# A change to a kernel

A Trainium2 kernel in raw Bass for eight cores. Each change is traced through the code before it is run; then its result is given, and at the end why.

## The inputs

From the reference program:

~~~python
kernel_name = 'mk_prb_d2_jaxref_1024_93e422'
~~~

The reference program's inputs, by name, type and shape, before any split over the cores:

~~~text
L0_attn_x: float32 [8, 2048, 1024]
L0_attn_Wq: float32 [64, 1024]
L0_attn_Wk: float32 [64, 1024]
L0_attn_Wv: float32 [64, 1024]
L0_ffn_Wg: float32 [1024, 8]
L0_ffn_A: float32 [8, 1024, 16]
L0_ffn_B: float32 [8, 16, 1024]
L1_attn_Wq: float32 [1024, 512]
L1_attn_Wk: float32 [1024, 512]
L1_attn_Wv: float32 [1024, 1024]
L1_attn_Wgk1: float32 [1024, 16]
L1_attn_Wgk2: float32 [16, 512]
L1_attn_bgk2: float32 [512]
L1_attn_Wg: float32 [1024, 1024]
L1_attn_gnw: float32 [64]
L1_attn_Wo: float32 [1024, 1024]
L1_ffn_gate_w: float32 [8, 1024]
L1_ffn_gate_b: float32 [8]
L1_ffn_rms_w: float32 [8]
L1_ffn_w1: float32 [8, 1024, 2048]
L1_ffn_b1: float32 [8, 2048]
L1_ffn_w2: float32 [8, 2048, 1024]
L1_ffn_b2: float32 [8, 1024]
~~~

## The kernel

This version passes the check below. Parts that the changes do not touch are left out, as marked.

~~~python
import numpy as np
import concourse.bass as bass
import concourse.mybir as mybir
from concourse.bass_utils import run_bass_kernel_spmd
F32 = mybir.dt.float32
BF16 = mybir.dt.bfloat16
I32 = mybir.dt.int32
AF = mybir.ActivationFunctionType
ALU = mybir.AluOpType
AX = mybir.AxisListType
NCORE = 8
T = 2048
D = 1024
F32EPS = float(np.finfo(np.float32).eps)
RSCALE = float(32.0 ** -0.5)
MAGIC = 1597463007.0
NT = 4
NCH = 16
NC = 128
NG = 8
LSLOT = 6
G0SLOT = 72
GSLOT = 96
PROD = ((6, 2), (0, 0), (3, 4), (4, 5), (2, 3), (5, 1), (1, 6))
ORDER = (("a", 0), ("p", 5), ("p", 6), ("a", 1), ("p", 0), ("p", 1), ("a", 2), ("p", 2), ("p", 3), ("a", 3), ("p", 4))
TURN = (("p", 5), ("p", 6), ("p", 0), ("p", 1), ("p", 2), ("p", 3), ("p", 4), ("a", 0), ("a", 1), ("a", 2), ("a", 3))
POINTS = (("a", 0), ("a", 1), ("a", 2), ("a", 3), ("p", 1), ("p", 3), ("p", 4), ("p", 6))
def turns(c):
    return c % 32 == 0 and 0 < c < NC
def order(c):
    return TURN if turns(c) else ORDER
def chunk_of(c, kind, n):
    k = c if kind == "a" else (c - 1 if n < 5 else c - 2)
    return k if 0 <= k < NC else None
def split_units(c, ev):
    if c + 1 >= NC:
        return ()
    if turns(c):
        return {("a", 1): (0,), ("a", 2): (1,), ("a", 3): (2, 3)}.get(ev, ())
    return {("p", 6): (0,), ("p", 1): (1,), ("p", 3): (2,), ("p", 4): (3,)}.get(ev, ())
def cast_pair(c, ev):
    if c >= NC:
        return None
    return ({("a", 1): 0, ("a", 3): 1} if turns(c) else {("p", 0): 0, ("p", 4): 1}).get(ev)
def prep_core_inputs(inputs, c):
    f = np.float32
    ac = np.ascontiguousarray
    a = lambda n: np.asarray(inputs[n]).astype(f, copy=False)
    d = {}
    d["x"] = ac(a("L0_attn_x")[c])
    fold = lambda w: ac(w.reshape(8, 128, w.shape[1]).transpose(1, 0, 2).reshape(128, 8 * w.shape[1]))
    d["wqk"] = fold(np.concatenate([a("L0_attn_Wq").T, a("L0_attn_Wk").T, a("L0_attn_Wq").T], axis=1))
    d["wvg"] = fold(np.concatenate([a("L0_attn_Wv").T, a("L0_ffn_Wg")], axis=1))
    d["aall"] = fold(a("L0_ffn_A").transpose(1, 0, 2).reshape(1024, 128))
    d["ball"] = ac(a("L0_ffn_B").reshape(128, 1024))
# ... lines 56 to 69 left out
    d["gnwc"] = ac(np.tile(a("L1_attn_gnw"), 2).reshape(128, 1))
# ... lines 71 to 82 left out
def build_program():
    nc = bass.Bass("TRN2", target_bir_lowering=False, dynamic_dma_scratch_size=2048)
    ein = lambda n, s: nc.dram_tensor(n, s, F32, kind="ExternalInput").ap()
    scr = lambda n, s, dt: nc.dram_tensor(n, s, dt, kind="Internal").ap()
# ... lines 87 to 97 left out
    out = nc.dram_tensor("out", [T, D], F32, kind="ExternalOutput").ap()
# ... lines 99 to 104 left out
    BASE = 2176
    KB = 1024
    def place(name, off, shape, dt=F32):
        return nc.alloc_sbuf_tensor_at(name, shape, dt, offset=BASE + off)
    def pack(start, *specs):
        tiles, off = [], start
        for name, shape, dt, size in specs:
            tiles.append(place(name, off, shape, dt))
            off += shape[1] * size
        return tiles
# ... lines 115 to 118 left out
    FB = 13056
    XH, XL = pack(FB, ("XH", [128, 4096], BF16, 2), ("XL", [128, 4096], BF16, 2))
    W1H, W1L = pack(FB + 16 * KB, ("W1H", [128, 4096], BF16, 2), ("W1L", [128, 4096], BF16, 2))
    STG, = pack(FB + 32 * KB, ("STG", [128, 2048], F32, 4))
    HCH, HCL = pack(FB + 40 * KB, ("HCH", [128, 7168], BF16, 2), ("HCL", [128, 7168], BF16, 2))
    ACC, = pack(FB + 68 * KB, ("ACC", [128, 7168], F32, 4))
    HF, = pack(FB + 96 * KB, ("HF", [128, 2048], F32, 4))
    W2R, = pack(FB + 104 * KB, ("W2R", [128, 6144], BF16, 2))
    PIN, PT = pack(FB + 116 * KB, ("PIN", [128, 1536], F32, 4), ("PT", [128, 1024], F32, 4))
    PO, = pack(FB + 126 * KB, ("PO", [128, 3584], BF16, 2))
    XNTM, = pack(FB + 133 * KB, ("XNTM", [128, 2048], F32, 4))
    ATT, = pack(FB + 141 * KB, ("ATT", [128, 1024], F32, 4))
    HME, CWB, CWX, VTIL = pack(FB + 8 * KB, ("HME", [128, 512], F32, 4), ("CWB", [128, 512], F32, 4),
                               ("CWX", [128, 512], F32, 4), ("VTIL", [128, 128], F32, 4))
    ZER, = pack(FB + 15 * KB, ("ZER", [64, 128], F32, 4))
    XNF0, = pack(FB + 40 * KB, ("XNF0", [128, 8192], F32, 4))
    STRIP, = pack(FB + 40 * KB, ("STRIP", [128, 4096], F32, 4))
    OT, = pack(FB + 40 * KB, ("OT", [128, 1024], F32, 4))
    WQK, AALL, BALL = pack(FB + 72 * KB, ("WQK", [128, 1536], F32, 4), ("AALL", [128, 1024], F32, 4),
# ... lines 138 to 141 left out
    XB = FB + 145 * KB
    SF0, = pack(FB + 68 * KB, ("SF0", [128, 4096], F32, 4))
    X, = pack(XB, ("X", [128, 16384], F32, 4))
    SF, SH, SL = pack(XB, ("SF", [128, 2048], F32, 4), ("SH", [128, 2048], BF16, 2),
# ... lines 146 to 152 left out
    OGF, = pack(XB + 16 * KB, ("OGF", [128, 2048], F32, 4))
    ps = nc.alloc_psum_tensor("ps", [128, 4096], F32)
    def view(t, col, dims, p0=0, n=128):
        w = t.shape[1]
        return bass.AP(t, p0 * w + col, [[w, n]] + dims)
    def bank(b, a=0, z=512):
        return ps[:, b * 512 + a: b * 512 + z]
    def sm(a, z):
        return SM[:, a:z]
    RMSW = (0, 8)
    NORMG = (8, 24)
    GNWC = (24, 25)
    GZB = (25, 26)
    DEC = (26, 34)
    RSO = (34, 66)
    SQO = (66, 98)
    TMO = (98, 130)
    LG = (130, 162)
    EG = (162, 194)
    MX8 = (194, 226)
    LNA, LNY, LNT = (226, 230), (230, 234), (234, 238)
    MV = (238, 246)
    BNS = (246, 294)
    M21, RDN = (294, 298), (298, 302)
    SMX, SSM, SRC = (302, 308), (308, 312), (312, 314)
    GA, GY, GT = (226, 228), (230, 232), (234, 236)
    sem = lambda n: nc.alloc_semaphore(n)
    sems = lambda n, k: [nc.alloc_semaphore(f"{n}{i}") for i in range(k)]
# ... lines 181 to 192 left out
    hme_rdy, lora_mm, lora_add = sem("hme_rdy"), sem("lora_mm"), sem("lora_add")
    s_mm, max_rdy, s_exp, vtil_rdy, av_mm, att_rdy = (sem("s_mm"), sem("max_rdy"), sem("s_exp"),
                                                      sem("vtil_rdy"), sem("av_mm"), sem("att_rdy"))
    ot_rdy, ott_mm = sem("ot_rdy"), sem("ott_mm")
    x1_rdy, xnx_rdy, xl_rdy = sem("x1_rdy"), sem("xnx_rdy"), sem("xl_rdy")
# ... lines 198 to 207 left out
    ogt_mm, ogf_rdy, xa_add = sem("ogt_mm"), sem("ogf_rdy"), sem("xa_add")
    def prep_load(e, m):
        cp, p, h = m // 8, m % 8 // 4, m % 4
        if m >= 3:
            e.wait_ge(p_lo, m - 2)
        for b, place0 in ((0, 2), (1, 0)):
            e.dma_start(out=view(PIN, (m % 3) * 512 + place0 * 128, [[128, 2], [1, 128]]),
                        in_=bass.AP(w2_d.tensor, (4 * cp + 2 * p + b) * 131072 + h * 128,
                                    [[1024, 128], [512, 2], [1, 128]])).then_inc(pf_in[m % 3], 16)
    def prep_store(e, m):
        cp, p, h = m // 8, m % 8 // 4, m % 4
        e.wait_ge(p_lo, m + 1)
        e.dma_start(out=bass.AP(w2c_d.tensor, cp * 7 * 262144 + p * 1024 + h * 256,
                                [[2048, 128], [262144, 7], [1, 256]]),
                    in_=view(PO, (m % 2) * 1792, [[256, 7], [1, 256]])).then_inc(p_out[m % 2], 16)
    def prep_task(sp):
        return 16 + sp
    units = []
    for c in range(NC + 2):
        for kind, n in order(c):
            k = chunk_of(c, kind, n)
            if k is not None:
                units += [("a", k, n, 0)] if kind == "a" else [("p", k, n, 0), ("p", k, n, 1)]
    place_of = {u: r for r, u in enumerate(units)}
    def fbank(kind, k, n, q=0):
        return place_of[(kind, k, n, q)] % 4
    def bank_free(t, kind, k, n, q=0):
        r = place_of[(kind, k, n, q)] - 4
        if r < 0:
            return
        pk, pc, pn, pq = units[r]
        if pk == "a":
            t.wait_ge(h_act, 4 * pc + pn + 1)
        else:
            t.wait_ge(y_acc, 14 * pc + 2 * pn + pq + 1)
    def slab_src(idx):
        k = idx % 64
        if k < 8:
            return wq1[k * 128:(k + 1) * 128, :]
        if k < 16:
            return wk1[(k - 8) * 128:(k - 7) * 128, :]
        w = (wv1, wg1, wo1)[(k - 16) // 16]
        dh, dc = ((k - 16) % 16) // 8, (k - 16) % 8
        return w[dc * 128:(dc + 1) * 128, dh * 512:(dh + 1) * 512]
    KQ, KE, KK, KV, KGLA, KG, KOT, KO = 2, 12, 14, 22, 38, 54, 71, 74
    def slab_slot(k):
        if k < 8:
            return KQ + k
        if k < 16:
            return KK + k - 8
        if k < 32:
            return KV + k - 16
        if k < 48:
            return KG + k - 32
        return KO + k - 48
    slab_of_slot = {slab_slot(k): k for k in range(64)}
    with nc.Block() as blk:
        @blk.sync
        def _(e):
# ... lines 267 to 276 left out
            for dst, src in ((TRI, tri_d), (HMASK, hmask_d), (SEG, seg_d), (B1S, b1c_d), (GZ, gz_d),
                             (WGK2B, wgk2b_d), (sm(*RMSW), rmswt_d), (sm(*GNWC), gnwc_d),
                             (SM[0:64, GZB[0]:GZB[1]], gzb_d)):
                e.dma_start(out=dst[:] if dst in (TRI, HMASK, SEG, B1S, GZ, WGK2B) else dst,
                            in_=src[:]).then_inc(c_in, 16)
            def stage_load(n):
                if n >= 2:
                    e.wait_ge(w_lo, n - 1)
                e.dma_start(out=STG[:, (n % 2) * 1024:(n % 2 + 1) * 1024], in_=w1_d[n % 128]).then_inc(stage_in[n % 2], 16)
            prep_load(e, 0)
            for n in range(2):
                stage_load(n)
            prep_load(e, 1)
            prep_load(e, 2)
            for m in range(3, 16):
                prep_store(e, m - 3)
                prep_load(e, m)
            for n in range(2, 6):
                stage_load(n)
            for ci in range(4):
                e.wait_ge(x1_rdy, ci + 1)
                e.dma_start(out=x1_d[ci * 128:(ci + 1) * 128, :],
                            in_=X[:, ci * 1024:(ci + 1) * 1024]).then_inc(x1a_out, 16)
            for ci in range(4):
                e.wait_ge(xnx_rdy, ci + 1)
                e.dma_start(out=xnf_d[ci * 128:(ci + 1) * 128, :],
                            in_=SF0[:, ci * 1024:(ci + 1) * 1024]).then_inc(sf0_out, 16)
            def group_loads(s):
                g, k = (s - G0SLOT) // GSLOT, (s - G0SLOT) % GSLOT
                if g >= NG or s < G0SLOT:
                    return
                if s == G0SLOT:
                    e.wait_ge(x1b_out, 192)
                    e.wait_ge(st_out[0], 288)
                    e.wait_ge(st_out[1], 288)
                    e.wait_ge(sf0_out, 64)
                    e.dma_start(out=XNF.ap().rearrange("p (a b) -> p a b", b=1024),
                                in_=xnf_d[0:256, :].rearrange("(a p) b -> p a b", p=128)).then_inc(xnf_in, 16)
                    for idx in range(3):
                        e.dma_start(out=SLAB[:, idx * 512:(idx + 1) * 512],
                                    in_=slab_src(idx)).then_inc(slab_in[idx], 16)
                if k in slab_of_slot:
                    idx = g * 64 + slab_of_slot[k] + 3
                    if idx < NG * 64:
                        if idx >= 4:
                            e.wait_ge(slab_mm, idx - 3)
                        e.dma_start(out=SLAB[:, (idx % 4) * 512:(idx % 4 + 1) * 512],
                                    in_=slab_src(idx)).then_inc(slab_in[idx % 4], 16)
                if k == KG + 16 and g + 1 < NG:
                    e.wait_ge(slab_mm, g * 64 + 48)
                    e.dma_start(out=XNF.ap().rearrange("p (a b) -> p a b", b=1024),
                                in_=xnf_d[(g + 1) * 256:(g + 2) * 256, :].rearrange("(a p) b -> p a b", p=128)
                                ).then_inc(xnf_in, 16)
                if k == KOT + 2:
                    e.wait_ge(ogt_mm, 2 * g + 2)
                    e.dma_start(out=OB.ap().rearrange("p (a b) -> p a b", b=1024),
                                in_=x1_d[g * 256:(g + 1) * 256, :].rearrange("(a p) b -> p a b", p=128)
                                ).then_inc(xab_in, 16)
                if k == KO + 16:
                    e.wait_ge(xa_add, 2 * g + 2)
                    e.dma_start(out=xa_d[g * 256:(g + 1) * 256, :].rearrange("(a p) b -> p a b", p=128),
                                in_=OB.ap().rearrange("p (a b) -> p a b", b=1024)).then_inc(xa_out, 16)
            def ln1_stores(s):
                if s % LSLOT == 4 and s < 12 * LSLOT:
                    ci = 4 + s // LSLOT
                    rows = slice(ci * 128, (ci + 1) * 128)
                    p = ci % 2
                    e.wait_ge(x1_rdy, ci + 1)
                    e.dma_start(out=x1_d[rows, :], in_=X[:, ci * 1024:(ci + 1) * 1024]).then_inc(x1b_out, 16)
                    e.wait_ge(xnx_rdy, ci + 1)
                    e.dma_start(out=xnf_d[rows, :], in_=SF[:, p * 1024:(p + 1) * 1024]).then_inc(st_out[p], 16)
                    e.dma_start(out=xh_d[rows, :], in_=SH[:, p * 1024:(p + 1) * 1024]).then_inc(st_out[p], 16)
                    e.wait_ge(xl_rdy, ci + 1)
                    e.dma_start(out=xl_d[rows, :], in_=SL[:, p * 1024:(p + 1) * 1024]).then_inc(st_out[p], 16)
            def w2_load(pr):
                if not 0 <= pr < 7 * NC:
                    return
                cp, i = (pr // 7) % 32, pr % 7
                if pr >= 3:
                    e.wait_ge(y_mm, 2 * (pr - 2))
                if pr < 224:
                    e.wait_ge(p_out[0], 64 * (cp + 1))
                    e.wait_ge(p_out[1], 64 * (cp + 1))
                k = cp * 7 + PROD[i][1]
                e.dma_start(out=W2R[:, (pr % 3) * 2048:(pr % 3 + 1) * 2048],
                            in_=w2c_d[k * 128:(k + 1) * 128, :]).then_inc(w2r_in[pr % 3], 16)
            def xa_load(tt, tc):
                r0 = tt * 512 + tc * 128
                if tt or tc >= 2:
                    e.wait_ge(o_out[tc % 2], 16 * (2 * tt + tc // 2))
                e.dma_start(out=XNTM[:, (tc % 2) * 1024:(tc % 2 + 1) * 1024],
                            in_=xa_d[r0:r0 + 128, :]).then_inc(xar_in[tc % 2], 16)
            def out_store(tt, tc):
                r0 = tt * 512 + tc * 128
                e.wait_ge(o_fin, tt * 4 + tc + 1)
                e.dma_start(out=out[r0:r0 + 128, :],
                            in_=XNTM[:, (tc % 2) * 1024:(tc % 2 + 1) * 1024]).then_inc(o_out[tc % 2], 16)
            def split_load(n):
                if n + 2 < 4 * NC:
                    stage_load(n + 2)
            def prep_point(sp):
                m = prep_task(sp)
                if m - 3 < 256:
                    prep_store(e, m - 3)
                if m < 256:
                    prep_load(e, m)
            for c in range(NC + 2):
                closing = c % 32 == 1 and c > 1
                point = 8 * c
                for x, (kind, n) in enumerate(order(c)):
                    k = chunk_of(c, kind, n)
                    if kind == "p":
                        pr = 7 * (c - 1 if n < 5 else c - 2) + n
                        w2_load(pr + 2)
                    if x == 0 and c:
                        for u in (2, 3) if turns(c - 1) else (3,):
                            split_load(4 * c + u)
                    if kind == "a" and c + 1 < NC and n >= (2 if turns(c) else 1):
                        split_load(4 * (c + 1) + n - (2 if turns(c) else 1))
                    if turns(c) and x == 0:
                        e.wait_ge(h_mm, 4 * c)
                        for dst, src in ((XH, xh_d), (XL, xl_d)):
                            e.dma_start(out=dst.ap().rearrange("p (a b) -> p a b", b=1024),
                                        in_=src[c // 32 * 512:(c // 32 + 1) * 512, :].rearrange("(a p) b -> p a b", p=128)
                                        ).then_inc(xhl_in, 16)
                    if c % 32 == 0 and c and x == 10:
                        tt = c // 32 - 1
                        e.wait_ge(xa_out, 16 * (2 * tt + 2))
# ... lines 405 to 417 left out
                    if (kind, n) in POINTS:
                        group_loads(point)
                        prep_point(point)
                        ln1_stores(point)
                        point += 1
            e.wait_ge(o_out[0], 128)
            e.wait_ge(o_out[1], 128)
        @blk.gpsimd
        def _(q):
            def low(m):
                q.wait_ge(p_hi, m + 1)
                for src, k, n in ((PIN[:, (m % 3) * 512:(m % 3) * 512 + 384], 0, 3),
                                  (PT[:, (m % 2) * 512:(m % 2) * 512 + 512], 3, 4)):
                    o = (m % 2) * 1792 + k * 256
                    op = q.tensor_tensor(view(PO, o + 128, [[256, n], [1, 128]]),
                                         src.rearrange("p (a b) -> p a b", b=128),
                                         view(PO, o, [[256, n], [1, 128]]), ALU.subtract)
                op.then_inc(p_lo, 1)
            for m in range(256):
                if m == 90:
                    q.wait_ge(x1b_out, 192)
                    q.wait_ge(st_out[0], 288)
                    q.wait_ge(st_out[1], 288)
                    q.memset(QBD[:], 0.0)
                    q.memset(HS[:], 0.0).then_inc(qz_rdy, 1)
                b21, b22, b11, b12 = (PIN[:, (m % 3) * 512 + k * 128:(m % 3) * 512 + (k + 1) * 128] for k in range(4))
                t1, t2, t3, t4 = (PT[:, (m % 2) * 512 + k * 128:(m % 2) * 512 + (k + 1) * 128] for k in range(4))
                q.drain()
                q.wait_ge(pf_in[m % 3], 32 * (m // 3 + 1))
# ... lines 447 to 455 left out
        def pe_transposes(t, ci):
            b0 = 4 + 2 * (ci % 2)
            for dc in range(8):
                mm = t.transpose(ps[:, b0 * 512 + dc * 128: b0 * 512 + dc * 128 + 128],
                                 XNTM[:, (ci % 2) * 1024 + dc * 128:(ci % 2) * 1024 + dc * 128 + 128], EYE[:])
            mm.then_inc(tr_mm, 1)
        def pe_layer0(t):
            t.wait_ge(eye_in, 32)
            t.wait_ge(one_rdy, 1)
            for dh in range(2):
                mm = t.matmul(bank(dh), ONES8[:], B2T[:, dh * 512:(dh + 1) * 512], start=True, stop=True)
            mm.then_inc(b2_mm, 1)
            for ci in range(4):
# ... lines 469 to 474 left out
            for tt in range(4):
                xb = (tt % 2) * 4096
                t.wait_ge(xnf0_rdy, 4 * tt + 4)
                t.wait_ge(vg_rd, tt) if tt else None
                for ch in range(4):
                    for dc in range(8):
# ... lines 481 to 510 left out
                for u in range(8):
# ... lines 512 to 514 left out
                    if u >= 2:
                        t.wait_ge(lora_add, 8 * tt + u - 1)
                    t.matmul(bank(3 if u % 2 == 0 else 1), HME[:, ch * 128:(ch + 1) * 128],
                             BALL[:, dh * 512:(dh + 1) * 512], start=True, stop=True).then_inc(lora_mm, 1)
            def scores(hh):
                kc, it, u = hh // 2, hh % 2, hh % 3
                if hh == 0:
                    t.wait_ge(vg_rd, 4)
                    t.wait_ge(qk_rdy, 4)
                    t.wait_ge(lora_add, 32)
                if hh == 1:
                    t.wait_ge(hme_rdy, 4)
                if hh == 2:
                    t.wait_ge(xnf0_rdy, 16)
                if hh >= 3:
                    t.wait_ge(s_exp, hh - 2)
                for h in range(2):
                    mm = t.matmul(bank(2 * u + h), K2[64 * h: 64 * h + 64, kc * 128:(kc + 1) * 128],
                                  Q2[64 * h: 64 * h + 64, it * 512: it * 512 + 512], start=True, stop=True,
                                  tile_position=(64 * h, 0))
                mm.then_inc(s_mm, 1)
            for hh in range(3):
                scores(hh)
            for it in range(2):
                t.matmul(bank(6 + it), ZER[:], K2[0:64, 0:512], start=True, stop=False)
            for kc in range(16):
                if 2 * kc + 3 < 32:
                    if kc:
                        scores(2 * kc + 2)
                    scores(2 * kc + 3)
                t.wait_ge(vtil_rdy, kc + 1)
                for it in range(2):
                    for h in range(2):
                        q0 = (kc % 2) * 2048 + h * 1024 + it * 512
                        mm = t.matmul(ps[64 * h: 64 * h + 64, 3072 + it * 512: 3584 + it * 512],
                                      VTIL[:, (kc % 2) * 64:(kc % 2) * 64 + 64], STRIP[:, q0: q0 + 512],
                                      start=False, stop=(kc == 15), tile_position=(0, 64 * h))
                mm.then_inc(av_mm, 1)
            t.wait_ge(ot_rdy, 1)
            for b in range(8):
                mm = t.transpose(ps[:, b * 128:(b + 1) * 128], OT[:, b * 128:(b + 1) * 128], EYE[:])
            mm.then_inc(ott_mm, 1)
            for ci in range(4):
                t.wait_ge(xn_rdy, 16 + ci + 1)
                if ci == 1:
                    t.wait_ge(ot_rdy, 1)
                if ci >= 2:
                    t.wait_ge(xl_rdy, ci - 1)
                pe_transposes(t, ci)
        def pe_side(t):
            for s in range(G0SLOT):
                if s % LSLOT == 2 and s < 12 * LSLOT:
                    ci = 4 + s // LSLOT
                    t.wait_ge(xn_rdy, 16 + ci + 1)
                    t.wait_ge(xl_rdy, ci - 1)
                    pe_transposes(t, ci)
                yield
            def slab_wait(idx):
                t.wait_ge(slab_in[idx % 4], 16 * (idx // 4 + 1))
            def feature_slab(g, k, dc, b0):
                idx = g * 64 + k
                slab_wait(idx)
                for f in range(4):
                    mm = t.matmul(view(ps, (b0 + f // 2) * 512 + (f % 2) * 256, [[128, 2], [1, 128]]),
                                  SLAB[:, (idx % 4) * 512 + f * 128:(idx % 4) * 512 + f * 128 + 128],
                                  view(XNF, dc * 128, [[1024, 2], [1, 128]]),
                                  start=(dc == 0 and f % 2 == 0), stop=(dc == 7 and f % 2 == 1))
                mm.then_inc(slab_mm, 1)
            def token_slab(g, k, dc, b0, src):
                idx = g * 64 + k
                slab_wait(idx)
                for ch in range(2):
                    mm = t.matmul(bank(b0 + ch), src[:, ch * 1024 + dc * 128: ch * 1024 + dc * 128 + 128],
                                  SLAB[:, (idx % 4) * 512:(idx % 4) * 512 + 512],
                                  start=(dc == 0), stop=(dc == 7))
                mm.then_inc(slab_mm, 1)
            def intra(g, ch, j, b):
                t.matmul(bank(b), BUF1[:, j * 256 + ch * 128: j * 256 + ch * 128 + 128],
                         QBD[:, j * 512:(j + 1) * 512], start=True, stop=True).then_inc(a_mm, 1)
            def outputs(g, ch, j, b):
                c0 = (j % 2) * 256
                t.wait_ge(ats_rdy, g * 8 + ch * 4 + j + 1)
                t.matmul(bank(b, c0, c0 + 256), BUF2[:, j * 256 + ch * 128: j * 256 + ch * 128 + 128],
                         HS[:, j * 256:(j + 1) * 256], start=(j % 2 == 0), stop=False)
                for m in range(4):
                    mm = t.matmul(bank(b, c0 + m * 64, c0 + m * 64 + 64),
                                  ATS[:, (j % 2) * 512 + m * 128:(j % 2) * 512 + m * 128 + 128],
                                  V[:, ch * 1024 + (4 * j + m) * 64: ch * 1024 + (4 * j + m) * 64 + 64],
                                  start=False, stop=(j % 2 == 1 and m == 3))
                return mm
            def update(g, ch, jp, b):
                for j in (2 * jp, 2 * jp + 1):
                    mm = t.matmul(bank(b, (j % 2) * 256, (j % 2) * 256 + 256), KTL[:, j * 128:(j + 1) * 128],
                                  V[:, ch * 1024 + j * 256: ch * 1024 + j * 256 + 256],
                                  start=(j % 2 == 0), stop=(j % 2 == 1))
                mm.then_inc(d_mm, 1)
# ... lines 611 to 707 left out
        def _(t):
# ... lines 709 to 711 left out
            for c in range(NC + 2):
                for kind, n in order(c):
# ... lines 714 to 728 left out
                    if kind == "p" and k is not None:
# ... lines 730 to 733 left out
                        for q in range(2):
                            bank_free(t, "p", k, n, q)
                            yb = view(ps, fbank("p", k, n, q) * 512, [[128, 4], [1, 128]])
                            for p in range(2):
                                hcol = (k % 2) * 3584 + p * 1792 + PROD[n][0] * 256 + q * 128
                                wh = view(W2R, (pr % 3) * 2048 + p * 1024, [[256, 4], [1, 128]])
                                wl = view(W2R, (pr % 3) * 2048 + p * 1024 + 128, [[256, 4], [1, 128]])
                                t.matmul(yb, HCH[:, hcol: hcol + 128], wh, start=(p == 0), stop=False)
                                t.matmul(yb, HCH[:, hcol: hcol + 128], wl, start=False, stop=False)
                                mm = t.matmul(yb, HCL[:, hcol: hcol + 128], wh, start=False, stop=(p == 1))
                            mm.then_inc(y_mm, 1)
                    if (kind, n) in POINTS:
                        next(side)
        def act_split(s, n):
            u = n % 4
            s.wait_ge(stage_in[n % 2], 16 * (n // 2 + 1))
            s.activation(W1H[:, u * 1024:(u + 1) * 1024], STG[:, (n % 2) * 1024:(n % 2 + 1) * 1024],
                         AF.Copy).then_inc(w_hi, 1)
        def act_prep(s, m):
            if m >= 256:
                return
            s.wait_ge(p_add, m + 1)
            if m >= 2:
                s.wait_ge(p_out[m % 2], 16 * (m // 2))
            s.activation(view(PO, (m % 2) * 1792, [[256, 3], [1, 128]]),
                         view(PIN, (m % 3) * 512, [[128, 3], [1, 128]]), AF.Copy)
            s.activation(view(PO, (m % 2) * 1792 + 768, [[256, 4], [1, 128]]),
                         view(PT, (m % 2) * 512, [[128, 4], [1, 128]]), AF.Copy).then_inc(p_hi, 1)
        def act_layer0(s):
            s.wait_ge(b2_mm, 1)
            s.activation(B2B[:], ps[:, 0:1024], AF.Copy).then_inc(b2_rdy, 1)
            def evac0(ci):
                b0 = 4 + 2 * (ci % 2)
                s.wait_ge(tr_mm, ci + 1)
                xb = (ci // 4 % 2) * 4096 + (ci % 4) * 1024
                if ci >= 8 and ci % 4 == 0:
                    s.wait_ge(aa_mm, ci // 4 - 1)
                s.activation(XNF0[:, xb: xb + 1024], ps[:, b0 * 512: b0 * 512 + 1024],
                             AF.Copy).then_inc(xnf0_rdy, 1)
            for ci in range(4):
                evac0(ci)
            for tt in range(4):
                s.wait_ge(g1_rdy, tt + 1)
                s.activation(sm(*EG), sm(*EG), AF.Exp)
                s.activation(sm(*M21), sm(*M21), AF.Exp).then_inc(g_exp, 1)
                act_prep(s, 4 * tt)
                s.wait_ge(qk_mm, tt + 1)
                qr, kr = (0, 64) if tt < 2 else (64, 0)
                s.activation(Q2[qr: qr + 64, (tt % 2) * 512:(tt % 2) * 512 + 512], ps[qr: qr + 64, 512:1024], AF.Copy)
                s.activation(K2[kr: kr + 64, tt * 512:(tt + 1) * 512], ps[kr: kr + 64, 512:1024], AF.Copy)
                s.activation(K2[qr: qr + 64, tt * 512:(tt + 1) * 512], ps[kr: kr + 64, 512:1024],
                             AF.Copy).then_inc(qk_rdy, 1)
                if tt < 3:
                    for ci in range(4 * tt + 4, 4 * tt + 8):
                        evac0(ci)
                for j in range(1, 4 if tt < 3 else 2):
                    act_prep(s, 4 * tt + j)
            for kc in range(16):
                p = kc % 2
                s.wait_ge(max_rdy, kc + 1)
                if kc >= 2:
                    s.wait_ge(av_mm, kc - 1)
                for h in range(2):
                    b0 = 2 * ((2 * kc + h) % 3)
                    s.activation(view(STRIP, p * 2048 + h * 512, [[1024, 2], [1, 512]]),
                                 view(ps, b0 * 512, [[512, 2], [1, 512]]), AF.Exp,
                                 bias=sm(SMX[0] + p * 3 + 2, SMX[0] + p * 3 + 3),
                                 accum_out=sm(SSM[0] + p * 2 + h, SSM[0] + p * 2 + h + 1)).then_inc(s_exp, 1)
                if kc < 4:
                    act_split(s, kc)
            s.wait_ge(av_mm, 16)
            s.activation(OT[:], ps[:, 3072:4096], AF.Copy).then_inc(ot_rdy, 1)
            s.wait_ge(ott_mm, 1)
            s.activation(view(ATT, 0, [[512, 2], [64, 8], [1, 64]]),
                         view(ps, 0, [[64, 2], [128, 8], [1, 64]]), AF.Copy).then_inc(att_rdy, 1)
            for ci in range(4):
                b0 = 4 + 2 * (ci % 2)
                s.wait_ge(tr_mm, 16 + ci + 1)
                s.activation(XH[:, ci * 1024:(ci + 1) * 1024], ps[:, b0 * 512: b0 * 512 + 1024], AF.Copy)
                s.activation(SF0[:, ci * 1024:(ci + 1) * 1024], ps[:, b0 * 512: b0 * 512 + 1024],
                             AF.Copy).then_inc(xnx_rdy, 1)
        def act_side(s):
            for k in range(G0SLOT):
                if k % LSLOT == 2 and k < 12 * LSLOT:
                    ci = 4 + k // LSLOT
                    p, b0 = ci % 2, 4 + 2 * (ci % 2)
                    if ci < 6:
                        s.wait_ge(x1a_out, 64)
                    else:
                        s.wait_ge(st_out[p], 48 * ((ci - 4) // 2))
                    s.wait_ge(tr_mm, 16 + ci + 1)
                    s.activation(SH[:, p * 1024:(p + 1) * 1024], ps[:, b0 * 512: b0 * 512 + 1024], AF.Copy)
                    s.activation(SF[:, p * 1024:(p + 1) * 1024], ps[:, b0 * 512: b0 * 512 + 1024],
                                 AF.Copy).then_inc(xnx_rdy, 1)
                yield
            for g in range(NG):
                for k in range(GSLOT):
                    if k == 0:
                        s.wait_ge(z_mm, g + 1)
# ... lines 833 to 869 left out
                    for dh, kg in ((0, KG + 7), (1, KG + 15)):
                        if k == kg:
                            if dh == 0:
                                s.wait_ge(sq_rd, 2 * g + 2)
                            else:
                                s.wait_ge(og_rdy, 2 * g + 1)
                            s.wait_ge(slab_mm, g * 64 + 40 + 8 * dh)
# ... lines 877 to 884 left out
                    yield
            while True:
                yield
        @blk.scalar
        def _(s):
# ... lines 890 to 892 left out
            for c in range(NC + 2):
                point = 8 * c
                for kind, n in order(c):
                    if kind == "a" and c < NC:
                        hp = 2 * c + n // 2
                        place0 = 6 if n % 2 == 0 else 0
                        s.wait_ge(h_mm, 4 * c + n + 1)
                        if n % 2 == 0 and hp:
                            s.wait_ge(h_lo, hp)
                        s.activation(HF[:, place0 * 256: place0 * 256 + 512], bank(fbank("a", c, n)), AF.Gelu,
                                     bias=B1S[:, (c % 32) * 4 + n:(c % 32) * 4 + n + 1]).then_inc(h_act, 1)
                    p = cast_pair(c, (kind, n))
                    if p is not None:
                        hcol = (c % 2) * 3584 + p * 1792
                        s.wait_ge(h_add, 2 * c + p + 1)
                        if p == 0 and c >= 2:
                            s.wait_ge(y_mm, 14 * (c - 1))
                        s.activation(HCH[:, hcol: hcol + 1792], HF[:, 0:1792], AF.Copy).then_inc(h_hi, 1)
                    for u in split_units(c, (kind, n)):
                        act_split(s, 4 * (c + 1) + u)
                    if (kind, n) in POINTS:
                        act_prep(s, prep_task(point) - 2)
                        next(side)
                        point += 1
        def rsqrt(v, a, y, tmp):
            v.drain()
            v.tensor_scalar(sm(*y).bitcast(I32), sm(*a).bitcast(I32), -0.5, MAGIC, ALU.mult, ALU.add)
            for _ in range(3):
                v.drain()
                v.scalar_tensor_tensor(sm(*tmp), sm(*y), -0.5, sm(*y), ALU.mult, ALU.mult)
                v.drain()
                v.tensor_tensor(sm(*tmp), sm(*tmp), sm(*a), ALU.mult)
                v.drain()
                v.scalar_tensor_tensor(sm(*y), sm(*tmp), 1.5, sm(*y), ALU.add, ALU.mult)
            v.drain()
        def bn(v, ci, q):
            for h in range(2):
                v.bn_stats(sm(BNS[0] + q * 12 + h * 6, BNS[0] + q * 12 + h * 6 + 6),
                           X[:, ci * 1024 + h * 512: ci * 1024 + h * 512 + 512])
        def aggregate(v, nq):
            v.drain()
            for q in range(nq):
                v.bn_aggr(sm(MV[0] + 2 * q, MV[0] + 2 * q + 2),
                          view(SM, BNS[0] + q * 12, [[6, 2], [1, 6]]))
            v.drain()
            v.tensor_scalar(sm(LNA[0], LNA[0] + nq), view(SM, MV[0] + 1, [[2, nq]]), 1e-5, None, ALU.add)
            rsqrt(v, (LNA[0], LNA[0] + nq), (LNY[0], LNY[0] + nq), (LNT[0], LNT[0] + nq))
        def normalize(v, ci, q):
            v.tensor_scalar(XNTM[:, (ci % 2) * 1024:(ci % 2 + 1) * 1024], X[:, ci * 1024:(ci + 1) * 1024],
                            sm(MV[0] + 2 * q, MV[0] + 2 * q + 1), sm(LNY[0] + q, LNY[0] + q + 1),
                            ALU.subtract, ALU.mult).then_inc(xn_rdy, 1)
        def add_attention(v, ci):
            v.tensor_tensor(X[:, ci * 1024:(ci + 1) * 1024], X[:, ci * 1024:(ci + 1) * 1024],
                            view(ATT, ci * 64, [[0, 16], [1, 64]]), ALU.add).then_inc(x1_rdy, 1)
        def dve_split(v, n):
            u = n % 4
            v.wait_ge(w_hi, n + 1)
            v.tensor_tensor(W1L[:, u * 1024:(u + 1) * 1024], STG[:, (n % 2) * 1024:(n % 2 + 1) * 1024],
                            W1H[:, u * 1024:(u + 1) * 1024], ALU.subtract).then_inc(w_lo, 1)
        def dve_layer0(v):
# ... lines 953 to 969 left out
            for tt in range(4):
# ... lines 971 to 985 left out
                v.wait_ge(g_exp, tt + 1)
                v.tensor_scalar(sm(*RDN), sm(*M21), 1.0, None, ALU.add)
                v.tensor_tensor(lg4, lg4, view(SM, MX8[0] + 1, [[8, 4], [0, 8]]), ALU.is_ge)
                v.drain()
# ... lines 990 to 1001 left out
                v.wait_ge(aa_mm, tt + 1)
                if tt:
                    v.wait_ge(lora_mm, 8 * tt)
                v.tensor_tensor(HME[:], bank(2), CWB[:], ALU.mult).then_inc(hme_rdy, 1)
                for u in range(8):
                    ch, dh = u // 2, u % 2
                    v.wait_ge(lora_mm, 8 * tt + u + 1)
                    xs = X[:, (tt * 4 + ch) * 1024 + dh * 512:(tt * 4 + ch) * 1024 + dh * 512 + 512]
                    v.tensor_tensor(xs, xs, bank(3 if u % 2 == 0 else 1), ALU.add).then_inc(lora_add, 1)
            for kc in range(16):
                p = kc % 2
                mx = SMX[0] + p * 3
                for h in range(2):
                    hh = 2 * kc + h
                    v.wait_ge(s_mm, hh + 1)
                    b0 = 2 * (hh % 3)
                    v.reduce_max(sm(mx + h, mx + h + 1), ps[:, b0 * 512: b0 * 512 + 1024], axis=AX.X, negate=True)
                v.drain()
                v.tensor_tensor(sm(mx + 2, mx + 3), sm(mx, mx + 1), sm(mx + 1, mx + 2), ALU.min).then_inc(max_rdy, 1)
                v.wait_ge(s_exp, 2 * kc + 2)
                sc = SSM[0] + p * 2
                v.tensor_tensor(sm(SRC[0], SRC[1] - 1), sm(sc, sc + 1), sm(sc + 1, sc + 2), ALU.add)
                v.drain()
                v.reciprocal(sm(SRC[0] + 1, SRC[1]), sm(SRC[0], SRC[1] - 1))
                v.drain()
                if kc >= 2:
                    v.wait_ge(av_mm, kc - 1)
                v.tensor_scalar(VTIL[:, p * 64:(p + 1) * 64], VT0[:, kc * 64:(kc + 1) * 64],
                                sm(SRC[0] + 1, SRC[1]), None, ALU.mult).then_inc(vtil_rdy, 1)
                if kc < 4:
                    dve_split(v, kc)
            v.wait_ge(att_rdy, 1)
            v.drain()
            for ci in range(4):
                add_attention(v, ci)
            v.drain()
            for ci in range(4):
                bn(v, ci, ci)
            aggregate(v, 4)
            def low0(ci):
                b0 = 4 + 2 * (ci % 2)
                v.wait_ge(xnx_rdy, ci + 1)
                v.tensor_tensor(XL[:, ci * 1024:(ci + 1) * 1024], ps[:, b0 * 512: b0 * 512 + 1024],
                                XH[:, ci * 1024:(ci + 1) * 1024], ALU.subtract).then_inc(xl_rdy, 1)
            for ci in range(4):
                if ci >= 2:
                    v.wait_ge(tr_mm, 16 + ci - 1)
                normalize(v, ci, ci)
                if ci >= 1:
                    low0(ci - 1)
            low0(3)
        def dve_side(v):
            for s in range(G0SLOT):
                ci = 4 + s // LSLOT
                if s % LSLOT == 0 and s < 12 * LSLOT:
                    v.drain()
                    add_attention(v, ci)
                    v.drain()
                    bn(v, ci, 0)
                    aggregate(v, 1)
                    v.wait_ge(tr_mm, 16 + ci - 1)
                    normalize(v, ci, 0)
                if s % LSLOT == 3 and s < 12 * LSLOT:
                    p, b0 = ci % 2, 4 + 2 * (ci % 2)
                    v.wait_ge(xnx_rdy, ci + 1)
                    v.tensor_tensor(SL[:, p * 1024:(p + 1) * 1024], ps[:, b0 * 512: b0 * 512 + 1024],
                                    SH[:, p * 1024:(p + 1) * 1024], ALU.subtract).then_inc(xl_rdy, 1)
                yield
            def block_diagonal(g, ch):
                for m in range(4):
                    op = v.tensor_copy(view(QBD, m * 128, [[512, 4], [1, 128]], 32 * m, 32),
                                       view(BUF2, ch * 128, [[256, 4], [1, 128]], 32 * m, 32))
                op.then_inc(qbd_rdy, 1)
            def mask(g, ch, j):
                v.wait_ge(a_mm, g * 8 + ch * 4 + j + 1)
                v.tensor_tensor(view(ATS, (j % 2) * 512, [[128, 4], [1, 128]]),
                                view(ps, (5 - j % 2) * 512, [[128, 4], [1, 128]]),
                                view(TRI, 0, [[0, 4], [1, 128]]), ALU.mult).then_inc(ats_rdy, 1)
            def decay(g, ch, jp):
                v.wait_ge(d_mm, 4 * g + 2 * ch + jp + 1)
                hs = HS[:, jp * 512:(jp + 1) * 512]
                v.drain()
                v.tensor_tensor(hs, hs, bank(5 - jp), ALU.add)
                v.drain()
                for j in (2 * jp, 2 * jp + 1):
                    op = v.scalar_tensor_tensor(HS[:, j * 256:(j + 1) * 256], HS[:, j * 256:(j + 1) * 256],
                                                sm(DEC[0] + 2 * j + ch, DEC[0] + 2 * j + ch + 1), HMASK[:],
                                                ALU.mult, ALU.mult)
                op.then_inc(hs_rdy, 1)
            for g in range(NG):
                lg2 = view(SM, LG[0], [[8, 2], [1, 8]])
                eg2 = view(SM, EG[0], [[8, 2], [1, 8]])
                for k in range(GSLOT):
# ... lines 1095 to 1151 left out
                    for ch, kr in ((0, KGLA + 8), (1, KGLA + 16)):
                        if k == kr:
                            v.wait_ge(sq_rdy, 2 * g + ch + 1)
                            v.tensor_reduce(sm(SQO[0] + ch * 16, SQO[0] + ch * 16 + 16),
                                            view(TH, 0, [[64, 16], [1, 64]]), AX.X, ALU.add).then_inc(sq_rd, 1)
                    if k == KGLA + 17:
                        v.drain()
# ... lines 1159 to 1194 left out
            def h_adds(hp):
                v.wait_ge(h_act, 2 * hp + 2)
                v.tensor_tensor(hf(2), hf(7), hf(1), ALU.add)
                v.tensor_tensor(hf(4), hf(6), hf(7), ALU.subtract)
                v.drain()
                v.tensor_tensor(hf(3), hf(2), hf(6), ALU.subtract)
                v.drain()
                v.tensor_tensor(hf(5), hf(0), hf(3), ALU.subtract).then_inc(h_add, 1)
            def h_low(c, p):
                hcol = (c % 2) * 3584 + p * 1792
                v.wait_ge(h_hi, 2 * c + p + 1)
                v.drain()
                v.tensor_tensor(HCL[:, hcol: hcol + 1792], HF[:, 0:1792], HCH[:, hcol: hcol + 1792],
                                ALU.subtract).then_inc(h_lo, 1)
# ... lines 1209 to 1227 left out
            def combine(i):
                for to, of in ((), ((1, 0),), ((2, 0),), ((3, 2),), ((2, 4), (4, 3)), ((5, 2),), ((6, 3),))[i]:
                    v.drain()
                    v.tensor_tensor(acc(to), acc(to), acc(of), ALU.add)
            def final(tt, tc):
                ct, q = tt * 4 + tc, tc % 2
                v.wait_ge(xar_in[q], 16 * (2 * tt + tc // 2 + 1))
                v.drain()
                for dh in range(2):
                    k = ((1, 5), (6, 4))[tc // 2][dh]
                    xo = XNTM[:, q * 1024 + dh * 512: q * 1024 + dh * 512 + 512]
                    op = v.scalar_tensor_tensor(xo, ACC[:, k * 1024 + q * 512: k * 1024 + q * 512 + 512],
                                                sm(NORMG[0] + ct, NORMG[0] + ct + 1), xo, ALU.mult, ALU.add)
                op.then_inc(o_fin, 1)
# ... lines 1242 to 1266 left out
def kernel(**inputs):
    nc = build_program()
    in_maps = [prep_core_inputs(inputs, cc) for cc in range(NCORE)]
    res = run_bass_kernel_spmd(nc, in_maps, core_ids=list(range(NCORE)))
    return np.stack([res.results[cc]["out"] for cc in range(NCORE)], axis=0)
~~~

## The check

Each version is built for the chip and then run in the instruction-level simulator with its race detector on. The run must end, and the outputs must be finite and agree with the reference within bounds. A version can fail by a data race, a semaphore race, a deadlock, NaN or inf, wrong values, a read of memory that it has not written, or a refusal by the build. The simulator fills memory that was never written with NaN and refuses most reads of bytes that still belong to an earlier tile.

## Change 1, to the kernel above

~~~diff
--- before.py
+++ after.py
@@ -20,7 +20,9 @@
 NG = 8
 LSLOT = 6
 G0SLOT = 72
+LEAD = 2
 GSLOT = 96
+PRE = 48
 PROD = ((6, 2), (0, 0), (3, 4), (4, 5), (2, 3), (5, 1), (1, 6))
 ORDER = (("a", 0), ("p", 5), ("p", 6), ("a", 1), ("p", 0), ("p", 1), ("a", 2), ("p", 2), ("p", 3), ("a", 3), ("p", 4))
 TURN = (("p", 5), ("p", 6), ("p", 0), ("p", 1), ("p", 2), ("p", 3), ("p", 4), ("a", 0), ("a", 1), ("a", 2), ("a", 3))
@@ -221,7 +223,9 @@
                                 [[2048, 128], [262144, 7], [1, 256]]),
                     in_=view(PO, (m % 2) * 1792, [[256, 7], [1, 256]])).then_inc(p_out[m % 2], 16)
     def prep_task(sp):
-        return 16 + sp
+        if sp < G0SLOT:
+            return PRE + sp // 2 if sp % 2 else None
+        return None if sp % 16 == 15 else PRE + G0SLOT // 2 + (sp - G0SLOT) - (sp // 16 - G0SLOT // 16)
     units = []
     for c in range(NC + 2):
         for kind, n in order(c):
@@ -288,23 +292,23 @@
                 stage_load(n)
             prep_load(e, 1)
             prep_load(e, 2)
-            for m in range(3, 16):
+            for m in range(3, 43):
                 prep_store(e, m - 3)
                 prep_load(e, m)
-            for n in range(2, 6):
-                stage_load(n)
+                if m in (36, 37, 38, 39):
+                    stage_load(m - 34)
             for ci in range(4):
                 e.wait_ge(x1_rdy, ci + 1)
                 e.dma_start(out=x1_d[ci * 128:(ci + 1) * 128, :],
                             in_=X[:, ci * 1024:(ci + 1) * 1024]).then_inc(x1a_out, 16)
+            for m in range(43, PRE):
+                prep_store(e, m - 3)
+                prep_load(e, m)
             for ci in range(4):
                 e.wait_ge(xnx_rdy, ci + 1)
                 e.dma_start(out=xnf_d[ci * 128:(ci + 1) * 128, :],
                             in_=SF0[:, ci * 1024:(ci + 1) * 1024]).then_inc(sf0_out, 16)
             def group_loads(s):
-                g, k = (s - G0SLOT) // GSLOT, (s - G0SLOT) % GSLOT
-                if g >= NG or s < G0SLOT:
-                    return
                 if s == G0SLOT:
                     e.wait_ge(x1b_out, 192)
                     e.wait_ge(st_out[0], 288)
@@ -315,6 +319,9 @@
                     for idx in range(3):
                         e.dma_start(out=SLAB[:, idx * 512:(idx + 1) * 512],
                                     in_=slab_src(idx)).then_inc(slab_in[idx], 16)
+                g, k = (s - G0SLOT - LEAD) // GSLOT, (s - G0SLOT - LEAD) % GSLOT
+                if not 0 <= g < NG:
+                    return
                 if k in slab_of_slot:
                     idx = g * 64 + slab_of_slot[k] + 3
                     if idx < NG * 64:
@@ -376,6 +383,8 @@
                     stage_load(n + 2)
             def prep_point(sp):
                 m = prep_task(sp)
+                if m is None:
+                    return
                 if m - 3 < 256:
                     prep_store(e, m - 3)
                 if m < 256:
@@ -434,7 +443,7 @@
                                          view(PO, o, [[256, n], [1, 128]]), ALU.subtract)
                 op.then_inc(p_lo, 1)
             for m in range(256):
-                if m == 90:
+                if m == PRE + G0SLOT // 2 + 2:
                     q.wait_ge(x1b_out, 192)
                     q.wait_ge(st_out[0], 288)
                     q.wait_ge(st_out[1], 288)
@@ -562,7 +571,7 @@
                     t.wait_ge(xl_rdy, ci - 1)
                 pe_transposes(t, ci)
         def pe_side(t):
-            for s in range(G0SLOT):
+            for s in range(G0SLOT + LEAD):
                 if s % LSLOT == 2 and s < 12 * LSLOT:
                     ci = 4 + s // LSLOT
                     t.wait_ge(xn_rdy, 16 + ci + 1)
@@ -776,18 +785,19 @@
                 s.wait_ge(g1_rdy, tt + 1)
                 s.activation(sm(*EG), sm(*EG), AF.Exp)
                 s.activation(sm(*M21), sm(*M21), AF.Exp).then_inc(g_exp, 1)
-                act_prep(s, 4 * tt)
+                act_prep(s, 7 * tt)
                 s.wait_ge(qk_mm, tt + 1)
                 qr, kr = (0, 64) if tt < 2 else (64, 0)
                 s.activation(Q2[qr: qr + 64, (tt % 2) * 512:(tt % 2) * 512 + 512], ps[qr: qr + 64, 512:1024], AF.Copy)
                 s.activation(K2[kr: kr + 64, tt * 512:(tt + 1) * 512], ps[kr: kr + 64, 512:1024], AF.Copy)
                 s.activation(K2[qr: qr + 64, tt * 512:(tt + 1) * 512], ps[kr: kr + 64, 512:1024],
                              AF.Copy).then_inc(qk_rdy, 1)
-                if tt < 3:
-                    for ci in range(4 * tt + 4, 4 * tt + 8):
-                        evac0(ci)
-                for j in range(1, 4 if tt < 3 else 2):
-                    act_prep(s, 4 * tt + j)
+                for j in range(4):
+                    if tt < 3:
+                        evac0(4 * tt + 4 + j)
+                    act_prep(s, 7 * tt + 1 + j)
+                for j in range(5, 7):
+                    act_prep(s, 7 * tt + j)
             for kc in range(16):
                 p = kc % 2
                 s.wait_ge(max_rdy, kc + 1)
@@ -799,8 +809,10 @@
                                  view(ps, b0 * 512, [[512, 2], [1, 512]]), AF.Exp,
                                  bias=sm(SMX[0] + p * 3 + 2, SMX[0] + p * 3 + 3),
                                  accum_out=sm(SSM[0] + p * 2 + h, SSM[0] + p * 2 + h + 1)).then_inc(s_exp, 1)
-                if kc < 4:
-                    act_split(s, kc)
+                if 1 <= kc < 14:
+                    act_prep(s, 27 + kc)
+                if kc in (8, 10, 12, 14):
+                    act_split(s, (kc - 8) // 2)
             s.wait_ge(av_mm, 16)
             s.activation(OT[:], ps[:, 3072:4096], AF.Copy).then_inc(ot_rdy, 1)
             s.wait_ge(ott_mm, 1)
@@ -812,8 +824,10 @@
                 s.activation(XH[:, ci * 1024:(ci + 1) * 1024], ps[:, b0 * 512: b0 * 512 + 1024], AF.Copy)
                 s.activation(SF0[:, ci * 1024:(ci + 1) * 1024], ps[:, b0 * 512: b0 * 512 + 1024],
                              AF.Copy).then_inc(xnx_rdy, 1)
+                act_prep(s, 41 + ci)
+            act_prep(s, 45)
         def act_side(s):
-            for k in range(G0SLOT):
+            for k in range(G0SLOT + LEAD):
                 if k % LSLOT == 2 and k < 12 * LSLOT:
                     ci = 4 + k // LSLOT
                     p, b0 = ci % 2, 4 + 2 * (ci % 2)
@@ -911,7 +925,9 @@
                     for u in split_units(c, (kind, n)):
                         act_split(s, 4 * (c + 1) + u)
                     if (kind, n) in POINTS:
-                        act_prep(s, prep_task(point) - 2)
+                        m = prep_task(point)
+                        if m is not None:
+                            act_prep(s, m - 2)
                         next(side)
                         point += 1
         def rsqrt(v, a, y, tmp):
@@ -1008,16 +1024,24 @@
                     v.wait_ge(lora_mm, 8 * tt + u + 1)
                     xs = X[:, (tt * 4 + ch) * 1024 + dh * 512:(tt * 4 + ch) * 1024 + dh * 512 + 512]
                     v.tensor_tensor(xs, xs, bank(3 if u % 2 == 0 else 1), ALU.add).then_inc(lora_add, 1)
+            def maximum(kc, h):
+                hh, mx = 2 * kc + h, SMX[0] + kc % 2 * 3
+                v.wait_ge(s_mm, hh + 1)
+                b0 = 2 * (hh % 3)
+                v.reduce_max(sm(mx + h, mx + h + 1), ps[:, b0 * 512: b0 * 512 + 1024], axis=AX.X, negate=True)
+            def both(kc):
+                mx = SMX[0] + kc % 2 * 3
+                v.drain()
+                v.tensor_tensor(sm(mx + 2, mx + 3), sm(mx, mx + 1), sm(mx + 1, mx + 2), ALU.min).then_inc(max_rdy, 1)
+            maximum(0, 0)
+            maximum(0, 1)
+            both(0)
             for kc in range(16):
                 p = kc % 2
-                mx = SMX[0] + p * 3
-                for h in range(2):
-                    hh = 2 * kc + h
-                    v.wait_ge(s_mm, hh + 1)
-                    b0 = 2 * (hh % 3)
-                    v.reduce_max(sm(mx + h, mx + h + 1), ps[:, b0 * 512: b0 * 512 + 1024], axis=AX.X, negate=True)
-                v.drain()
-                v.tensor_tensor(sm(mx + 2, mx + 3), sm(mx, mx + 1), sm(mx + 1, mx + 2), ALU.min).then_inc(max_rdy, 1)
+                if kc < 15:
+                    maximum(kc + 1, 0)
+                    maximum(kc + 1, 1)
+                    both(kc + 1)
                 v.wait_ge(s_exp, 2 * kc + 2)
                 sc = SSM[0] + p * 2
                 v.tensor_tensor(sm(SRC[0], SRC[1] - 1), sm(sc, sc + 1), sm(sc + 1, sc + 2), ALU.add)
@@ -1028,8 +1052,8 @@
                     v.wait_ge(av_mm, kc - 1)
                 v.tensor_scalar(VTIL[:, p * 64:(p + 1) * 64], VT0[:, kc * 64:(kc + 1) * 64],
                                 sm(SRC[0] + 1, SRC[1]), None, ALU.mult).then_inc(vtil_rdy, 1)
-                if kc < 4:
-                    dve_split(v, kc)
+                if kc in (8, 10, 12, 14):
+                    dve_split(v, (kc - 8) // 2)
             v.wait_ge(att_rdy, 1)
             v.drain()
             for ci in range(4):
@@ -1051,7 +1075,7 @@
                     low0(ci - 1)
             low0(3)
         def dve_side(v):
-            for s in range(G0SLOT):
+            for s in range(G0SLOT + LEAD):
                 ci = 4 + s // LSLOT
                 if s % LSLOT == 0 and s < 12 * LSLOT:
                     v.drain()
~~~

### Trace

1. The diff, hunk by hunk.
   - Constants: `LEAD = 2` and `PRE = 48` are added.
   - `prep_task`: tasks only at odd points below 72, and `None` at points with `sp % 16 == 15` from 72 on.
   - SP: the prep loop grows to `range(3, 43)`, `stage_load(2..5)` moves inside it at m = 36..39, and tasks 43..47 follow the x1 stores (`PIN`, `PO`, `STG`; `pf_in`, `p_out`, `p_lo`, `stage_in`, `w_lo`).
   - `group_loads` is shifted by `LEAD`; `prep_point` accepts `None`.
   - Pool: the memset of `QBD`/`HS` moves from m = 90 to 48+36+2 = 86.
   - Side generators: two more idle slots.
   - ACT: `act_prep` is spread through layer 0 and the score loop; `act_split` moves to kc = 8, 10, 12, 14.
   - DVE: maxima run one kc ahead (`SMX`, score banks 0..5); `dve_split` moves to kc = 8, 10, 12, 14.

2. Task numbering. The layer-0 `tt` trips emit `act_prep` 7tt, 7tt+1..7tt+4, then 7tt+5 and 7tt+6. Trip 0 covers 0..6 and trip 3 covers 21..27. The score loop gives 27+kc for kc = 1..13, so 28..40. The `ci` loop gives 41..44, and 45 follows. At point 1, `prep_task` is 48 and `act_prep(s, m - 2)` is 46. At point 71 the task is 48+35 = 83. At point 72 it is 84+0-(4-4) = 84. At 78 it is 90, 79 is `None`, and 80 gives 84+8-1 = 91. The sequence has no gap.

3. Do the earlier maxima break the score pipeline? `maximum(0, 0)`, `maximum(0, 1)` and `both(0)` give `max_rdy` 1. In trip 0, `maximum(1, 1)` waits `s_mm` 4, which is `scores(3)`; that needs `s_exp` 1, the first exp, which needs only `max_rdy` 1. Trip 8: `maximum(9, 1)` waits `s_mm` 20, `scores(19)` waits `s_exp` 17, and that exp needs `max_rdy` 9 and `av_mm` 7, both earlier. Trip 15 skips the maxima because `kc < 15` fails. No cycle arises here.

4. Can the early maxima overwrite live data? `both(kc+1)` rewrites the `SMX` parity of kc-1. Trip kc-1 on DVE already waited `s_exp` 2(kc-1)+2, so both exps that read that bias had completed. For `SSM`, the exp of kc waits `av_mm` kc-1, hence `vtil_rdy` kc-1, hence the DVE reads of trip kc-2. For PSUM, hh and hh+3 share a bank pair; `scores(hh+3)` waits `s_exp` hh+1, the completed exp of hh, and that exp followed its `max_rdy`. The DVE read of hh+3 waits for that matmul, so the PSUM skill page's collision of two engines on one bank and quadrant is avoided. These reads stay ordered.

5. ACT's waits inside `act_prep(m)`: `s.wait_ge(p_add, m + 1)` and `s.wait_ge(p_out[m % 2], 16 * (m // 2))`. Each `prep_store` adds 16 to `p_out[m % 2]`, so `act_prep(m)` requires the store of m-2 to be complete. In SP's loop that store is `prep_store(e, m - 3)` of trip (m-2)+3 = m+1. First instance: `act_prep(2)` waits `p_out[0]` 16, the store of 0, issued in trip 3. The relation matches.

6. SP's added waits: `if m in (36, 37, 38, 39): stage_load(m - 34)`, and `stage_load` holds `e.wait_ge(w_lo, n - 1)`. Trip 36 waits `w_lo` 1, trip 37 waits 2, trip 38 waits 3, trip 39 waits 4. `w_lo` rises once per `dve_split`, now at kc = 8, 10, 12, 14, each behind `v.wait_ge(w_hi, n + 1)` from the `act_split` of the same kc. The `act_split` stands after `act_prep(s, 27 + kc)` in ACT's order. Does each required store precede its blocking stage load?

7. Trip 36, n = 2. `w_lo` 1 needs `act_split(0)` at kc = 8, after `act_prep(35)`. That needs `p_out[1]` at 16*17 = 272: stores 1, 3, ..., 33, seventeen of them. Store 33 is issued in trip 36 ahead of the stage load. Its `p_add` 36 needs load 35, issued in trip 35. `stage_in[0]` 16 came from the initial `stage_load(0)`. DVE's kc = 8 needs `s_exp` 18, produced before `act_prep(35)`. SP passes this wait.

8. Trip 37, n = 3. SP issues `prep_store(34)` and `prep_load(37)`, then waits `w_lo` 2. That needs `dve_split(1)` at DVE's kc = 10, which waits `w_hi` 2 from `act_split(1)` at ACT's kc = 10. On the way, kc = 9 runs `act_prep(36)`, which needs `p_out[0]` 288: the eighteen even stores 0..34, all issued. ACT then reaches kc = 10 and `act_prep(s, 37)`.

9. `act_prep(37)` waits `p_out[1]` at 16*(37//2) = 288, eighteen odd stores, so store 35 is required. Odd stores issued through trip 37 are 1..33, seventeen, totalling 272. Store 35 is in trip 38, behind SP's wait for `w_lo` 2. The DMA skill page states that a semaphore wait happens on the issuing sequencer before dispatch, so SP's later store cannot go ahead of it. The cycle is SP `w_lo` 2 → DVE `w_hi` 2 → ACT `p_out[1]` 288 → SP trip 38.

10. Could another increment open the cycle? The only printed increments are `prep_store` for `p_out` and `dve_split` for `w_lo`. `w2_load`'s `64 * (cp + 1)` per parity, four stores of 16 per eight tasks, agrees with one 16 per store. The count is structural rather than a matter of timing: ACT cannot reorder the split above the prep. Trip 38 would meet the same shape: `w_lo` 3 needs `act_prep(39)`, which needs store 37 in trip 40.

11. Remaining places, briefly. Pool's memset before task 86 needs the last LN1 stores, issued at point 70, while task 86 is loaded at point 74, so that order looks consistent. The `LEAD` shift is consistent across the printed generators; parts of `pe_side`, `act_side` and `dve_side` are left out, so their inner slots are not judged. None of this is reached before the score loop stops.

12. Weighing: the one fault found is certain on every schedule. SP, ACT and DVE should stop around kc = 10, with PE then starved of `vtil_rdy`. No race or unwritten read was found ahead of it. The forecast is a deadlock.

Verdict before the run: it deadlocks (chance of passing: 3 in 100).

### Result

The version deadlocked.

~~~text
DeadlockException: Deadlock detected!
simulate(): machine quiescent with 5 timeline(s) still parked — deadlock:
  Core 0: SP waits for DVE, DVE waits for ACT, ACT waits for SP.
  Core 0: SP is stuck at I-321 (EventSemaphore, just before kernel.py:289): w_lo (Sem176) is 1 and must be >= 2. DVE I-44245 (TensorTensor, kernel.py:966) would add 1, but comes 1 instruction after I-44244, where DVE is stuck; 510 more instructions would add to it.
  Core 0: DVE is stuck at I-44244 (EventSemaphore, just before kernel.py:966): w_hi (Sem175) is 1 and must be >= 2. ACT I-39488 (Activation, kernel.py:759) would add 1, but comes 4 instructions after I-39484, where ACT is stuck; 510 more instructions would add to it.
  Core 0: ACT is stuck at I-39484 (EventSemaphore, just before kernel.py:767): p_out1 (Sem125) is 272 and must be >= 288. SP I-324 (DMACopy, kernel.py:222) would add 16, but comes 3 instructions after I-321, where SP is stuck; 110 more instructions would add to it.
  Core 0: PE is stuck at I-9332 (EventSemaphore, just before kernel.py:541): s_exp (Sem166) is 22 and must be >= 23. ACT I-39491 (Activation, kernel.py:808) would add 1, but comes 7 instructions after I-39484, where ACT is stuck; 9 more instructions would add to it.
  Core 0: PL is stuck at I-6338 (EventSemaphore, just before kernel.py:456): pf_in2 (Sem123) is 384 and must be >= 416. SP I-326 (DMACopy, kernel.py:216) would add 16, but comes 5 instructions after I-321, where SP is stuck; 145 more instructions would add to it.
~~~

## Trying a fix

Step 9 found this cycle: SP `w_lo` 1 of 2, DVE `w_hi` 1 of 2, ACT `p_out1` 272 of 288. Stage loads must follow stores 33, 35, 37, 38. Likewise at c = 30, `w2_load(203)` needs store 239, but point 240 issues only 238; fewer pauses mend that.

~~~diff
--- before.py
+++ after.py
@@ -226,5 +226,5 @@
         if sp < G0SLOT:
             return PRE + sp // 2 if sp % 2 else None
-        return None if sp % 16 == 15 else PRE + G0SLOT // 2 + (sp - G0SLOT) - (sp // 16 - G0SLOT // 16)
+        return None if sp % 32 == 31 else PRE + G0SLOT // 2 + (sp - G0SLOT) - (sp // 32 - G0SLOT // 32)
     units = []
     for c in range(NC + 2):
@@ -296,6 +296,6 @@
                 prep_store(e, m - 3)
                 prep_load(e, m)
-                if m in (36, 37, 38, 39):
-                    stage_load(m - 34)
+                if m in (36, 38, 40, 42):
+                    stage_load((m - 32) // 2)
             for ci in range(4):
                 e.wait_ge(x1_rdy, ci + 1)
~~~

Trips 36, 38, 40 and 42 have issued stores 33, 35, 37 and 39, enough for preps 35, 37, 39 and 40 before the four splits. With pauses only at `sp % 32 == 31`, point 240 stores task 244, past 239, and store 255 comes at point 251. Tasks stay consecutive, and task 86 stays at point 74. The risk is an ordering in the left-out Pool or group lines; it seems small. Chance of passing: 85 in 100.

The patched version passed the check.

The run confirms that both hunks together pass in the simulator; the patched version was not run on a chip. The second hunk cures the reported ring by moving three stage loads later, the fourth one trip further than its count of store 38 needs. The first hunk rests on a count of the printed lines: no run showed the stop at c = 30 or tested the hunk alone. It gives up about half of the change's pauses from point 72 on. A larger `PRE`, with the preps of layer 0 extended to match, might serve too, but no run tested it.

## Why change 1 failed

The rule that decides the case is that an engine must issue, before it blocks, every store on which the awaited increment depends. It rests on the counts in the code and on the DMA skill page's statement about waits on the issuing sequencer.

Before the change, `range(3, 16)` ended before `stage_load(2)`, and the score loop held splits but no prep. No split that a stage load awaited stood behind a store not yet issued.

A chip would hang too, since the same in-order streams hold the same waits.

The trace in hindsight. The forecast was right, and steps 8 and 9 decided it.

Step 10's "`w_lo` 3 needs `act_prep(39)`, which needs store 37 in trip 40" holds as a count: the split at kc = 12 comes after `act_prep(39)`, and store 37 is in trip 40. Trip 38 is never reached in the failing version, so its run does not show it.

Step 12 is false in "with PE then starved of `vtil_rdy`". `DVE` gives `vtil_rdy` for kc = 10 before it stops in `dve_split(1)`, so `PE` goes on and stops in `scores(25)`, waiting for `s_exp`. This does not change the result.

Step 6 puts each split after `act_prep(s, 27 + kc)`. That is false at kc = 14, where `if 1 <= kc < 14` skips the prep; the last prep before that split is `act_prep(40)` at kc = 13, which needs store 38. This does not change the result either.

Step 3's claim of no cycle among the maxima and step 11's reading of the `LEAD` shift and the memset order are consistent with the pass of the patched version, which leaves those lines as they were.

Step 2 checked that the task numbers have no gap, and step 10 checked how many stores `w2_load` asks for. Neither compared that count with the stores issued by each point. At c = 30 the printed lines are one store short. The failing version stopped long before that point, so its run does not show this.

To carry over. When stores and stage loads issued in order by one engine, or the conversions they wait for, are moved to new loop trips or points, compute for each blocking wait on that issuing engine the last store the awaited engine must see first, or that the wait itself counts, and check that this store is issued before the wait.
